# A change to a kernel

A Trainium2 kernel in raw Bass. Each change is traced through the code before it is run; then its result is given, and at the end why.

## The inputs

From the reference program:

~~~python
kernel_name = 'mk_audio_tower_d1_tok_audfeat2048_r4_898000'
~~~

The reference program's inputs, by name, type and shape:

~~~text
x: float32 [64, 750, 1]
L0_tok_W: float32 [512, 128]
L0_tok_b: float32 [512]
L0_attn_Wq: float32 [512, 2048]
L0_attn_bq: float32 [2048]
L0_attn_Wk: float32 [512, 2048]
L0_attn_bk: float32 [2048]
L0_attn_Wv: float32 [512, 2048]
L0_attn_bv: float32 [2048]
L0_attn_Wo: float32 [2048, 512]
L0_attn_bo: float32 [512]
L0_ffn_gate_w: float32 [2816, 512]
L0_ffn_down_w: float32 [512, 1408]
L0_ffn_gate_norm_w: float32 [512]
L0_ffn_down_norm_w: float32 [1408]
~~~

## The kernel

This version passes the check below. Parts that the changes do not touch are left out, as marked.

~~~python
from contextlib import ExitStack
import numpy as np
import concourse.bass as bass
from concourse import mybir
F32 = mybir.dt.float32
F32R = mybir.dt.float32r
BF16 = mybir.dt.bfloat16
ALU = mybir.AluOpType
ACT = mybir.ActivationFunctionType
AX = mybir.AxisListType
P = 128
B, SEQ = 64, 750
PATCH = 128
HOP = PATCH // 2
T = (SEQ - PATCH) // HOP + 1
N = B * T
NT = N // P
D = 512
KT = D // P
H = 16
DH = 128
PAIRS = H // 2
INTER = 1408
FT = INTER // P
EPS = 1e-5
SCALE = float(np.float32(1.0) / np.sqrt(np.float32(DH)))
MAGIC = 12582912.0
MASKED = -1.0e30
UNIT = 1024
GATE_UNITS = FT
DOWN_UNITS = (FT + 1) // 2
HALF_B = B // 2
GROUPS = (12, 10, 10)
GROUP_OFF = (0, 12, 22)
ROWS = tuple(T * g for g in GROUPS)
PACKED = (0, ROWS[0], ROWS[0] + ROWS[1])
# ... lines 37 to 48 stand in the diff
        n = np.arange(T * nb)
        t, b = n // nb, n % nb
        ok = (b[:, None] == b[None, :]) & (t[None, :] <= t[:, None])
        m[:T * nb, g, :T * nb] = np.where(ok, 0.0, MASKED)
    return m.reshape(R, 3 * R)
def build(nc, x, tok_w, tok_b, wq, bq, wk, bk, wv, bv, wo, bo, gate_w, down_w, gate_g, down_g, mask, ident, out):
    with ExitStack() as ctx:
        def sb(name, shape, dt=F32):
            return ctx.enter_context(nc.sbuf_tensor(name, shape, dt))
        def sem(name):
            return ctx.enter_context(nc.semaphore(name))
        acc = ctx.enter_context(nc.psum_tensor("acc", [P, NT, D], F32))
        ring = ctx.enter_context(nc.psum_tensor("ring", [P, 3, 512], F32))
        ring16 = ring[:, :, :].bitcast(BF16)
# ... lines 63 to 65 left out
        ones = sb("ones", [P, P])
# ... lines 67 to 70 left out
        res_b = sb("res_b", [2, D])
# ... lines 72 to 76 left out
        rstd_all = sb("rstd_all", [P, N])
        rstd_group = sb("rstd_group", [R, 6])
# ... lines 79 to 82 left out
        wq_sb = sb("wq_sb", [P, 2, KT, 2 * DH])
        fold_q = sb("fold_q", [P, 2, 2, P + 2])
        queries = sb("queries", [P, T * H * B])
        wkv_sb = sb("wkv_sb", [P, 2, KT, 2 * DH])
        wk_sb, wv_sb = wkv_sb[:, 0, :, :], wkv_sb[:, 1, :, :]
# ... lines 88 to 90 left out
        fold = sb("fold", [P, 2, 2, P + 2])
# ... lines 92 to 96 left out
        v_pair = sb("v_pair", [R, 6, 2 * DH])
# ... lines 98 to 103 left out
        o_lo = sb("o_lo", [P, 2, N], F32R)
        gate_raw = sb("gate_raw", [P, GATE_UNITS, UNIT])
        down_raw = sb("down_raw", [P, FT * D])
        tern = wq_sb[:, :, :, :].rearrange("p a k n -> p (a k n)").bitcast(BF16)[:, 0:3 * UNIT]\
# ... lines 108 to 114 stand in the diff
        w_deq = sb("w_deq", [P, 2])
        pt_raw = queries[:, 0:N]
        w_t = queries[:, 1024:1024 + D]
        h_emb = queries[:, 2048:2048 + NT * D].rearrange("p (t d) -> p t d", d=D)
        scaled = queries[:, 5120:5120 + N].rearrange("p (t d) -> p t d", d=P)
        diag = queries[:, 6144:6144 + N].rearrange("p (t d) -> p t d", d=P)
        patches = queries[:, 6784:6784 + N].rearrange("p (t d) -> p t d", d=P)
        tok_wb = queries[:, 7424:7424 + KT * (P + 2)].rearrange("p (k s) -> p k s", k=KT)
# ... lines 123 to 129 stand in the diff
            v = queries[:, taken[0]:taken[0] + words]
            taken[0] += words
# ... lines 132 to 148 left out
        ld_x, ld_id, ld_tokw, ld_tokb, ld_mask, ld_bias, ld_rows = (sem(f"ld_{n}") for n in (
            "x", "id", "tokw", "tokb", "mask", "bias", "rows"))
        ld_wq = [sem(f"ld_wq{n}") for n in range(2)]
        ld_wk, ld_wv, ld_wo = (sem(f"ld_{n}") for n in ("wk", "wv", "wo"))
        ld_gate, ld_down, st_out = sem("ld_gate"), sem("ld_down"), sem("st_out")
        ring_clear, const_sb, neg_half_sb, row_sum_set, wdeq_sb = (
            sem(n) for n in ("ring_clear", "const_sb", "neg_half_sb", "row_sum_set", "wdeq_sb"))
        w_turned, pt_turned, tok_mean, emb_ready, emb_opened, bias_turned, scaled_turned, rstd_spread, rstd_turned = (
            sem(n) for n in ("w_turned", "pt_turned", "tok_mean", "emb_ready", "emb_opened", "bias_turned", "scaled_turned",
                             "rstd_spread", "rstd_turned"))
        wt_emb_sb, pt_raw_sb, centred_sb, h_emb_sb, stats_sb, moments_sb, var_sb, rstd_sb = (
            sem(n) for n in ("wt_emb_sb", "pt_raw_sb", "centred_sb", "h_emb_sb", "stats_sb", "moments_sb",
                             "var_sb", "rstd_sb"))
        scaled_sb, diag_sb, pt_hi_sb, pt_lo_sb, rstd_all_sb, rstd_group_sb, bias_sb, id16_sb, mask_sb = (
            sem(n) for n in ("scaled_sb", "diag_sb", "pt_hi_sb", "pt_lo_sb", "rstd_all_sb", "rstd_group_sb",
                             "bias_sb", "id16_sb", "mask_sb"))
        foldq_ready, foldq_sb, turnq_ready, aqhi_sb, aqlo_sb, q_ready, q_biased, q_sb = (sem(n) for n in (
            "foldq_ready", "foldq_sb", "turnq_ready", "aqhi_sb", "aqlo_sb", "q_ready", "q_biased", "q_sb"))
        s_ready, max_sb, exp_sb, inv_sb, probs_sb, t_ready, t_sb = (sem(n) for n in (
            "s_ready", "max_sb", "exp_sb", "inv_sb", "probs_sb", "t_ready", "t_sb"))
        o_ready, ohi_sb, olo_sb, proj_done = (sem(n) for n in ("o_ready", "ohi_sb", "olo_sb", "proj_done"))
        foldk_ready, foldv_ready, foldk_sb, foldv_sb, turn_ready, ahi_sb, alo_sb, bv_ready, bv_sb = (
            sem(n) for n in ("foldk_ready", "foldv_ready", "foldk_sb", "foldv_sb", "turn_ready", "ahi_sb",
# ... lines 172 to 179 stand in the diff
        qt_ready, qt_sb, glu_ready, silu_sb, hid_sb, hid_sq_sb, hid_g_sb = (sem(n) for n in (
            "qt_ready", "qt_sb", "glu_ready", "silu_sb", "hid_sb", "hid_sq_sb", "hid_g_sb"))
        hid_ms_sb, hid_norm_sb, hid_scale_sb, hid_v_sb, hid_q_sb, ht_ready, ht_sb, down_ready, result_sb = (
            sem(n) for n in ("hid_ms_sb", "hid_norm_sb", "hid_scale_sb", "hid_v_sb", "hid_q_sb", "ht_ready",
                             "ht_sb", "down_ready", "result_sb"))
        rstd_packed_sb, ptg_sb, ld_norms, acc_final = (sem(n) for n in ("rstd_packed_sb", "ptg_sb", "ld_norms", "acc_final"))
        def tb(ap, b0, nb):
            return ap.rearrange("p (t b) -> p t b", b=B)[:, :, b0:b0 + nb]
        def group_b0(half, g):
            return half * HALF_B + GROUP_OFF[g]
        def packed(half, g):
            return slice(half * HALF_N + PACKED[g], half * HALF_N + PACKED[g] + ROWS[g])
        def chunk(i, n):
            return bass.ds(i * 2 * DH, 2 * DH) if not isinstance(i, int) else slice(i * 2 * DH, (i + 1) * 2 * DH)
        def span(start, size):
            return slice(start, start + size) if isinstance(start, int) else bass.ds(start, size)
# ... lines 196 to 253 left out
        def _(pe):
            read = {bank: (ring_clear, 1) for bank in range(3)}
            def take(bank, then_read):
                pe.wait_ge(*read[bank])
                read[bank] = then_read
                return ring[:, bank, :]
# ... lines 260 to 263 left out
            def folding(dst, w):
                for n in range(2):
                    for k in range(KT):
# ... lines 267 to 272 stand in the diff
            for k in range(KT):
                m = pe.transpose(r[:, k * P:(k + 1) * P], tok_wb[:, k, 0:P], id32[:, :])
# ... lines 275 to 288 left out
            for t in range(NT):
                pe.matmul(acc[:, t, :], pt_raw[:, t * P:(t + 1) * P], w_t, start=True, stop=True)\
                    .then_inc(emb_ready, 1)
# ... lines 292 to 304 stand in the diff
                for t in tiles:
                    m = pe.transpose(r[:, (t % 4) * P:(t % 4 + 1) * P], scaled[:, t, :], id32[:, :])
                m.then_inc(scaled_turned, 1)
            pe.wait_ge(diag_sb, NT)
            for bank, tiles in ((1, range(4)), (2, range(4, NT))):
                r = take(bank, (rstd_all_sb, bank))
# ... lines 311 to 331 stand in the diff
                pe.wait_ge(foldq_sb, p + 1)
# ... lines 333 to 339 stand in the diff
                for q in range(4):
                    r = take(QBANK[f"q{q}"], (q_biased, 4 * p + (q + 1)))
# ... lines 342 to 348 stand in the diff
                read.update({QBANK[f"q{q}"]: (q_biased, 8 * i + (q - 3)) for q in (1, 2, 3)})
                for n in range(2):
                    q_step(i, n)
# ... lines 352 to 365 stand in the diff
                pe.wait_ge(foldv_sb, p + 1)
                for n in range(4):
                    m = pe.transpose(r[:, n * P:(n + 1) * P], fold[:, n // 2, n % 2, 0:P], id32[:, :])
# ... lines 369 to 375 left out
            def keys(p, n):
                r = take(BANK[f"k{n}"], (k_biased, 4 * p + (n + 1)))
                if n == 0:
                    pe.wait_ge(ahi_sb, p + 1)
                    pe.wait_ge(alo_sb, p + 1)
                cols = slice(n % 2 * TH, (n % 2 + 1) * TH)
                split_mm(r[:, 0:TH], a_hi[:, n // 2, :], a_lo[:, n // 2, :], pt_hi[:, cols], pt_lo[:, cols])\
                    .then_inc(k_ready, 1)
            def values(p, n):
                r = take(BANK[f"v{n}"], (v_sb, 3 * p + (n + 1)))
                hi, lo = (a[:, 2:4, :].rearrange("p h d -> p (h d)") for a in (a_hi, a_lo))
                for gi in range(2 * n, 2 * n + 2):
                    half, g = divmod(gi, 3)
                    m = split_mm(r[0:ROWS[g], gi % 2 * 2 * DH:(gi % 2 + 1) * 2 * DH],
                                 ptg_hi[:, packed(half, g)], ptg_lo[:, packed(half, g)], hi, lo)
                m.then_inc(v_ready, 1)
# ... lines 392 to 410 left out
            def weigh(i, u):
                head, half = divmod(u, 2)
                r = take(BANK[f"o{u}"], (olo_sb, 4 * i + (u + 1)))
                pe.wait_ge(t_sb, 4 * i + (u + 1))
                if u == 0:
                    pe.wait_ge(v_sb, 3 * i + 3)
                o = r[:, 0:HALF_N].rearrange("p (t b) -> p t b", b=HALF_B)
                for g, nb in enumerate(GROUPS):
                    m = pe.matmul(o[:, :, GROUP_OFF[g]:GROUP_OFF[g] + nb],
# ... lines 420 to 425 stand in the diff
                    pe.wait_ge(wolo_sb, i + 1)
                cols = slice(t * P, (t + 1) * P)
                return split_mm(acc[:, t, :], o_hi[:, head, cols], o_lo[:, head, cols],
                                wo_hi[:, head, :], wo_lo[:, head, :], start=False, stop=stop)
            def turn_gate(n, count):
                take(BANK[f"w{n}"], (wt_sb, count))
                pe.wait_ge(tern_sb, count)
                for j in range(8):
                    k, r = divmod(j, 2)
                    m = pe.transpose(ring16[:, BANK[f"w{n}"], j * P:(j + 1) * P],
                                     tern[:, n, r * D + k * P:r * D + (k + 1) * P], id16[:, :])
                m.then_inc(wt_ready, 1)
            def turn_down(count, width=2 * P):
                take(BANK["w2"], (wt_sb, count))
                pe.wait_ge(tern_sb, count)
                for j in range(KT * width // P):
                    f, k = divmod(j, KT)
# ... lines 443 to 494 stand in the diff
            pe.wait_ge(ptg_sb, 12)
            for n in range(3):
                values(0, n)
            pe.wait_ge(mask_sb, 1)
            pe.wait_ge(id16_sb, 1)
            step(0, first=True)
            step(1)
# ... lines 502 to 522 stand in the diff
                for head in range(2):
                    m = project(PAIRS - 1, head, t, stop=head == 1)
# ... lines 525 to 581 left out
        def _(act):
            def copy(dst, src, scale=1.0, bias=0.0):
                return act.activation(dst, src, ACT.Copy, scale=scale, bias=bias)
            for bank, cols in ((1, slice(0, 4 * P)), (2, slice(4 * P, N))):
                act.wait_ge(pt_turned, bank)
                copy(pt_raw[:, cols], ring[:, bank, 0:cols.stop - cols.start]).then_inc(pt_raw_sb, 1)
            act.wait_ge(bias_turned, 1)
# ... lines 589 to 594 stand in the diff
            for bank, cols in ((1, slice(0, 4 * P)), (2, slice(4 * P, N))):
                act.wait_ge(rstd_spread, bank)
                copy(rstd_all[:, cols], ring[:, bank, 0:cols.stop - cols.start]).then_inc(rstd_all_sb, 1)
            def keep_fold_q(p, n):
                act.wait_ge(foldq_ready, p + 1)
                copy(fold_q[:, n, :, :], ring[:, QBANK["fold_q"], 0:2 * (P + 2)].rearrange("p (c s) -> p c s", c=2))\
                    .then_inc(foldq_sb, 1)
            def q_step(i, n, last=False, first=False):
                p = 2 * i + n
                act.wait_ge(turnq_ready, p + 1)
                copy(a_hi[:, 0:2, :], ring[:, QBANK["turn_q"], 0:2 * P].rearrange("p (c s) -> p c s", c=2))\
                    .then_inc(aqhi_sb, 1)
                if not last:
                    if not first:
                        act.wait_ge(q_sb, 4 * p)
                    keep_fold_q(p + 1, 1 - n)
                for q in range(4):
                    act.wait_ge(q_ready, 4 * p + (q + 1))
                    c = 2 * p + q // 2
# ... lines 614 to 620 stand in the diff
            with act.Fori(1, PAIRS // 2 - 1) as i:
                for n in range(2):
                    q_step(i, n)
            for n in range(2):
                q_step(PAIRS // 2 - 1, n, last=n == 1)
            def keep_fold(p, n):
                act.wait_ge((foldk_ready, foldv_ready)[n], p + 1)
                copy(fold[:, n, :, :], ring[:, BANK[("fold_k", "fold_v")[n]], 0:2 * (P + 2)]
                     .rearrange("p (c s) -> p c s", c=2), scale=(SCALE, 1.0)[n]).then_inc((foldk_sb, foldv_sb)[n], 1)
            def keep_turned(p):
                act.wait_ge(turn_ready, p + 1)
                copy(a_hi[:, :, :], ring[:, BANK["turn"], :].rearrange("p (c s) -> p c s", c=4)).then_inc(ahi_sb, 1)
            def keep_bias_v(p, first=False):
                act.wait_ge(bv_ready, p + 1)
                if not first:
                    act.wait_ge(v_sb, 3 * p)
                copy(bias_v_all[:, :], ring[0:R, BANK["bias_v"], 0:2 * DH]).then_inc(bv_sb, 1)
            def keep_keys(p, n, first=False):
                bias = bias_cols[:, H + n // 2:H + n // 2 + 1] if first else pair_bias[:, 0, n // 2:n // 2 + 1]
                if n == 0 and not first:
                    act.wait_ge(pairb_sb, 2 * p)
                act.wait_ge(k_ready, 4 * p + (n + 1))
                act.activation(k_pair[:, n // 2, n % 2 * TH:(n % 2 + 1) * TH], ring[:, BANK[f"k{n}"], 0:TH],
                               ACT.Identity, bias=bias).then_inc(k_biased, 1)
            def exponentials(i, u):
                act.wait_ge(max_sb, 4 * i + (u + 1))
                for g, rows in enumerate(ROWS):
                    e = act.activation(probs[0:rows, u, g * R:g * R + rows],
                                       ring[0:rows, BANK[f"s{u}"], g * R:g * R + rows], ACT.Exp,
                                       bias=neg_max[0:rows, u, g:g + 1], accum_out=row_sum[0:rows, u, g:g + 1])
                e.then_inc(exp_sb, 1)
            def keep_turned_probs(i, u):
                act.wait_ge(t_ready, 4 * i + (u + 1))
                copy(probs_t[:, u, :], ring[0:R, BANK[f"t{u}"], 0:HALF_N]).then_inc(t_sb, 1)
            def keep_weighted(i, u):
                head, half = divmod(u, 2)
# ... lines 657 to 659 left out
                act.activation(tb(o_hi[:, head, :], half * HALF_B, HALF_B),
                               ring[:, BANK[f"o{u}"], 0:HALF_N].rearrange("p (t b) -> p t b", b=HALF_B),
                               ACT.Identity, bias=pair_bias[:, 1, head:head + 1]).then_inc(ohi_sb, 1)
            def split_wo(i, first=False):
                act.wait_ge(ld_wo, 16 * i + 16)
# ... lines 665 to 671 stand in the diff
                    keep_fold(i + 1, 0)
                exponentials(i, 2)
# ... lines 674 to 708 stand in the diff
            keep_bias_v(0, first=True)
# ... lines 710 to 726 stand in the diff
                copy(dst, values, bias=-MAGIC).then_inc(rounded_sem, 1)
            def keep_residual(t):
                act.wait_ge(acc_final, t + 1)
                copy(h2[:, t, :], acc[:, t, :]).then_inc(h2_sb, 1)
# ... lines 731 to 765 left out
        def _(pool):
# ... lines 767 to 785 left out
            def take_biases(i):
                for n, col in enumerate((H + 2 * i + 2, 2 * H + 2 * i)):
                    pool.tensor_copy(pair_bias[:, n, :], bias_cols[:, span(col, 2)]).then_inc(pairb_sb, 1)
# ... lines 789 to 792 left out
            pool.wait_ge(q_sb, 4 * PAIRS)
            take_queries(0)
            take_biases(0)
            split_wo(0)
            pool.wait_ge(s_ready, 4)
# ... lines 798 to 807 stand in the diff
                pool.wait_ge(ms_sem, n + 1)
                pool.tensor_tensor(c["norm"][:, n:n + 1], c["ms"][:, n:n + 1], neg_half[:, 0:1], ALU.pow)\
                    .then_inc(norm_sem, 1)
            def weigh_hidden(t):
                pool.wait_ge(hid_sq_sb, t + 1)
                pool.tensor_scalar(c_hid["ms"][:, t:t + 1], c_hid["sq"][:, t:t + 1], 1.0 / INTER, EPS,
                                   ALU.mult, ALU.add).then_inc(hid_ms_sb, 1)
# ... lines 815 to 824 left out
        def _(dve):
# ... lines 826 to 845 left out
            for t in range(NT):
                dve.wait_ge(stats_sb, t + 1)
                dve.bn_aggr(moments[:, t, :], stats[:, t, :]).then_inc(moments_sb, 1)
            dve.wait_ge(moments_sb, NT)
            dve.tensor_scalar(var_eps[:, :], moments[:, :, 1], EPS, None, ALU.add).then_inc(var_sb, 1)
# ... lines 851 to 856 left out
            for n, (bank, cols) in enumerate(((2, slice(0, 4 * P)), (0, slice(4 * P, N)))):
# ... lines 858 to 871 stand in the diff
                p = 2 * i + n
                dve.wait_ge(aqhi_sb, p + 1)
                dve.tensor_tensor(a_lo[:, 0:2, :], ring[:, QBANK["turn_q"], 0:2 * P].rearrange("p (c s) -> p c s", c=2),
                                  a_hi[:, 0:2, :].bitcast(F32), ALU.subtract).then_inc(aqlo_sb, 1)
                for q in range(4):
                    dve.wait_ge(q_biased, 4 * p + (q + 1))
                    t0 = q % 2 * (T // 2)
                    dst = q_chunk(2 * p + q // 2, t0)
                    dve.scalar_tensor_tensor(dst, rstd_all[:, t0 * B:t0 * B + TH].rearrange("p (t b) -> p t b", b=B),
                                             fold_q[:, n, q // 2, P:P + 1], dst, ALU.mult, ALU.add).then_inc(q_sb, 1)
# ... lines 882 to 884 left out
            def turned_rest(p):
                dve.wait_ge(ahi_sb, p + 1)
                dve.tensor_tensor(a_lo[:, :, :], ring[:, BANK["turn"], :].rearrange("p (c s) -> p c s", c=4),
                                  a_hi[:, :, :].bitcast(F32), ALU.subtract).then_inc(alo_sb, 1)
            def finish_keys(p, n):
                cols = slice(n % 2 * TH, (n % 2 + 1) * TH)
                dst = k_pair[:, n // 2, cols]
                dve.wait_ge(k_biased, 4 * p + (n + 1))
                dve.scalar_tensor_tensor(dst, rstd_all[:, cols], fold[:, 0, n // 2, P:P + 1], dst, ALU.mult, ALU.add)\
                    .then_inc(k_sb, 1)
            def finish_values(p, n):
                if n == 0:
                    dve.wait_ge(bv_sb, p + 1)
                dve.wait_ge(v_ready, 3 * p + (n + 1))
                for gi in range(2 * n, 2 * n + 2):
                    rows = ROWS[gi % 3]
                    m = dve.scalar_tensor_tensor(v_pair[0:rows, gi, :], bias_v_all[0:rows, :], rstd_group[0:rows, gi:gi + 1],
                                                 ring[0:rows, BANK[f"v{n}"], gi % 2 * 2 * DH:(gi % 2 + 1) * 2 * DH],
                                                 ALU.mult, ALU.add)
                m.then_inc(v_sb, 1)
# ... lines 905 to 916 left out
            def weighted_rest(i, u):
                head, half = divmod(u, 2)
                dve.wait_ge(ohi_sb, 4 * i + (u + 1))
                dve.scalar_tensor_tensor(tb(o_lo[:, head, :], half * HALF_B, HALF_B),
                                         ring[:, BANK[f"o{u}"], 0:HALF_N].rearrange("p (t b) -> p t b", b=HALF_B),
# ... lines 922 to 928 stand in the diff
                maxima(i, 2)
                normalise(i, 1)
# ... lines 931 to 987 stand in the diff
                m = dve.tensor_scalar(w_mean[:, n:n + 1], ring[:, BANK["w0"], n:n + 1], 1.0 / size, 1e-5,
                                      ALU.mult, ALU.max)
            m.then_inc(mean_sb, 1)
# ... lines 991 to 1009 stand in the diff
                dve.bn_aggr(moments2[:, t, :], stats2[:, t, :]).then_inc(stats2_sb, 1)
                dve.wait_ge(stats2_sb, t + 1)
                dve.tensor_scalar(c_in["ms"][:, t:t + 1], moments2[:, t, 1:2], 1.0 + EPS, EPS * EPS,
                                  ALU.mult, ALU.add).then_inc(in_ms_sb, 1)
# ... lines 1014 to 1018 left out
                dve.tensor_scalar(col["scale"], col["inv"], col["norm"], 127.0, ALU.mult, ALU.mult)\
# ... lines 1020 to 1101 left out
~~~

## The check

Each version is built for the chip and then run in the instruction-level simulator with its race detector on. The run must end, and the outputs must be finite and agree with the reference within bounds. A version can fail by a data race, a semaphore race, a deadlock, NaN or inf, wrong values, a read of memory that it has not written, or a refusal by the build. The simulator fills memory that was never written with NaN and refuses most reads of bytes that still belong to an earlier tile. The race detector takes semaphore waits and drains, with what follows from them, as order. Queue order serves between TensorE's matmuls and transposes, except in the row-tile case below; on another engine it does not order a compute instruction's write after an earlier compute instruction's read, whatever the distance. It also counts as data races, when nothing orders them, two engines on one PSUM bank and 32-partition quadrant, reads included; two matmuls from different row tiles of one tiling mode into one bank and quadrant; and two Pool instructions in which different Q7 cores both read or both write the same 16 partitions, the cores being counted from each operand's start partition. A wait on an engine's compute instruction covers its earlier compute instructions. Most reads of SBUF or PSUM bytes last written under another tensor's name are refused, padding included.

## Change 1, to the kernel above

~~~diff
--- before.py
+++ after.py
@@ -37,12 +37,13 @@
 R = ROWS[0]
 HALF_N = T * HALF_B
 TH = N // 2
-STEP = ("s0", "s1", "fold_k", "s2", "s3", "fold_v", "t0", "t1", "turn", "t2", "t3", "bias_v",
-        "o0", "o1", "k0", "o2", "o3", "k1", "k2", "k3", "v0", "v1", "v2", "w0", "w1", "w2")
+STEP = ("s0", "s1", "fold_k", "s2", "s3", "fold_v", "t0", "t1", "turn", "t2", "t3", "bias_v", "o0", "o1",
+        "k0", "k1", "k2", "k3", "o2", "v0", "o3", "v1", "w0", "v2", "w1", "w2")
 BANK = {use: n % 3 for n, use in enumerate(STEP)}
 QSTEP = ("turn_q", "fold_q", "q0", "q1", "q2", "q3")
 QBANK = {use: n % 3 for n, use in enumerate(QSTEP)}
 UNITS_FROM = 2
+ACT_MAGNITUDES = 8
 def causal_mask():
     m = np.full((R, 3, R), MASKED, np.float32)
     for g, nb in enumerate(GROUPS):
@@ -108,7 +109,7 @@
             .rearrange("p (u n) -> p u n", n=UNIT)
         gate_t = gate_raw[:, :, :].rearrange("p u n -> p (u n)").bitcast(BF16)[:, 0:GATE_UNITS * UNIT]
         down_t = down_raw[:, :].bitcast(BF16)[:, 0:FT * D]
-        abs_sums = sb("abs_sums", [P, 6])
+        abs_sums = sb("abs_sums", [P, GATE_UNITS + DOWN_UNITS])
         abs_two = sb("abs_two", [P, 2])
         w_mean = sb("w_mean", [P, 2])
         w_scale = sb("w_scale", [P, 2])
@@ -123,7 +124,7 @@
         mask32 = queries[0:R, 7944:7944 + 3 * R]
         bias_rows = queries[0:3 * H, 8304:8304 + P]
         mean_w = queries[:, 8432:8432 + P]
-        rstd_packed = queries[0:1, 8560:8560 + N]
+        rstd_packed = v_pair[0:1, :, :].rearrange("p g d -> p (g d)")[:, 0:N]
         taken = [0]
         def in_queries(cols, dt=F32):
             words = cols if dt == F32 else cols // 2
@@ -172,8 +173,8 @@
                              "alo_sb", "bv_ready", "bv_sb"))
         k_ready, k_biased, k_sb, v_ready, v_sb = (sem(n) for n in ("k_ready", "k_biased", "k_sb", "v_ready", "v_sb"))
         qpair_sb, pairb_sb, wohi_sb, wolo_sb = (sem(n) for n in ("qpair_sb", "pairb_sb", "wohi_sb", "wolo_sb"))
-        abs_sb, abs_two_sb, sums_ready, mean_sb, clip_sb, wscale_sb, scaled_w, tern_sb, wt_ready, wt_sb = (
-            sem(n) for n in ("abs_sb", "abs_two_sb", "sums_ready", "mean_sb", "clip_sb", "wscale_sb",
+        abs_sb, abs_act_sb, abs_two_sb, sums_ready, mean_sb, clip_sb, wscale_sb, scaled_w, tern_sb, wt_ready, wt_sb = (
+            sem(n) for n in ("abs_sb", "abs_act_sb", "abs_two_sb", "sums_ready", "mean_sb", "clip_sb", "wscale_sb",
                              "scaled_w", "tern_sb", "wt_ready", "wt_sb"))
         h2_sb, chain, stats2_sb, in_ms_sb, in_norm_sb, in_scale_sb, in_v_sb, q_in_sb, in_deq_sb = (sem(n) for n in (
             "h2_sb", "chain", "stats2_sb", "in_ms_sb", "in_norm_sb", "in_scale_sb", "in_v_sb", "q_in_sb", "in_deq_sb"))
@@ -267,6 +268,10 @@
                         m = pe.matmul(dst[:, n * (P + 2):(n + 1) * (P + 2)], w[:, k, n * DH:(n + 1) * DH],
                                       centred[:, k, :], start=(k == 0), stop=(k == KT - 1))
                 return m
+            def fold_queries(p, i, half):
+                r = take(QBANK["fold_q"], (foldq_sb, p + 1))
+                pe.wait_ge(ld_wq[half], 16 * i + 16)
+                folding(r, wq_sb[:, half, :, :]).then_inc(foldq_ready, 1)
             pe.wait_ge(ld_id, 16)
             pe.wait_ge(ld_tokw, 32)
             r = take(0, (wt_emb_sb, 1))
@@ -292,13 +297,12 @@
             r = take(1, (bias_sb, 3))
             pe.wait_ge(ld_bias, 48)
             pe.transpose(r[:, 0:3 * H], bias_rows[:, :], id32[0:3 * H, 0:3 * H]).then_inc(bias_turned, 1)
-            pe.wait_ge(stats_sb, NT)
-            for t in range(NT):
+            pe.wait_ge(centred_sb, 1)
+            fold_queries(0, 0, 0)
+            for t in range(NT):
+                pe.wait_ge(stats_sb, t + 1)
                 pe.matmul(acc[:, t, :], pt_raw[:, t * P:(t + 1) * P], w_t, start=True, stop=False)\
                     .then_inc(emb_opened, 1)
-            pe.wait_ge(ld_rows, 32)
-            for t in range(NT):
-                pe.matmul(acc[:, t, :], ones[0:2, :], res_b[:, :], start=False, stop=False)
             pe.wait_ge(scaled_sb, NT)
             for bank, tiles in ((2, range(4)), (0, range(4, NT))):
                 r = take(bank, (pt_lo_sb, 1 if bank == 2 else 2))
@@ -311,21 +315,16 @@
                 for t in tiles:
                     m = pe.matmul(r[:, (t % 4) * P:(t % 4 + 1) * P], ones[:, :], diag[:, t, :], start=True, stop=True)
                 m.then_inc(rstd_spread, 1)
-            r = take(0, (rstd_group_sb, 1))
-            pe.wait_ge(rstd_packed_sb, 6)
-            for half in range(2):
-                for g, nb in enumerate(GROUPS):
-                    n = 3 * half + g
-                    m = pe.matmul(r[0:T * nb, 2 * n:2 * n + 2], rstd_packed[:, packed(half, g)],
-                                  ones[0:1, 0:2], start=True, stop=True)
-            m.then_inc(rstd_turned, 1)
-            pe.wait_ge(centred_sb, 1)
             pe.wait_ge(pt_hi_sb, 2)
             pe.wait_ge(pt_lo_sb, 2)
-            def fold_queries(p, i, half):
-                r = take(QBANK["fold_q"], (foldq_sb, p + 1))
-                pe.wait_ge(ld_wq[half], 16 * i + 16)
-                folding(r, wq_sb[:, half, :, :]).then_inc(foldq_ready, 1)
+            def fold_k(p):
+                r = take(BANK["fold_k"], (foldk_sb, p + 1))
+                pe.wait_ge(ld_wk, 16 * p + 16)
+                folding(r, wk_sb[:, :, :]).then_inc(foldk_ready, 1)
+            def fold_v(p):
+                r = take(BANK["fold_v"], (foldv_sb, p + 1))
+                pe.wait_ge(ld_wv, 16 * p + 16)
+                folding(r, wv_sb[:, :, :]).then_inc(foldv_ready, 1)
             def q_step(i, n, last=False):
                 p = 2 * i + n
                 r = take(QBANK["turn_q"], (aqlo_sb, p + 1))
@@ -333,7 +332,10 @@
                 for c in range(2):
                     m = pe.transpose(r[:, c * P:(c + 1) * P], fold_q[:, n, c, 0:P], id32[:, :])
                 m.then_inc(turnq_ready, 1)
-                if not last:
+                if last:
+                    fold_k(0)
+                    fold_v(0)
+                else:
                     fold_queries(p + 1, i + n, 1 - n)
                 pe.wait_ge(aqhi_sb, p + 1)
                 pe.wait_ge(aqlo_sb, p + 1)
@@ -342,7 +344,6 @@
                     cols = slice(q % 2 * TH, (q % 2 + 1) * TH)
                     split_mm(r[:, 0:TH], a_hi[:, q // 2, :], a_lo[:, q // 2, :], pt_hi[:, cols], pt_lo[:, cols])\
                         .then_inc(q_ready, 1)
-            fold_queries(0, 0, 0)
             for n in range(2):
                 q_step(0, n)
             with pe.Fori(1, PAIRS // 2 - 1) as i:
@@ -352,14 +353,6 @@
             read.update({QBANK[f"q{q}"]: (q_biased, 4 * (PAIRS - 3) + q + 1) for q in (1, 2, 3)})
             for n in range(2):
                 q_step(PAIRS // 2 - 1, n, last=n == 1)
-            def fold_k(p):
-                r = take(BANK["fold_k"], (foldk_sb, p + 1))
-                pe.wait_ge(ld_wk, 16 * p + 16)
-                folding(r, wk_sb[:, :, :]).then_inc(foldk_ready, 1)
-            def fold_v(p):
-                r = take(BANK["fold_v"], (foldv_sb, p + 1))
-                pe.wait_ge(ld_wv, 16 * p + 16)
-                folding(r, wv_sb[:, :, :]).then_inc(foldv_ready, 1)
             def turn_folds(p):
                 r = take(BANK["turn"], (alo_sb, p + 1))
                 pe.wait_ge(foldk_sb, p + 1)
@@ -420,6 +413,9 @@
                                   v_pair[0:ROWS[g], 3 * half + g, head * DH:(head + 1) * DH],
                                   probs_t[0:ROWS[g], u, PACKED[g]:PACKED[g] + ROWS[g]], start=True, stop=True)
                 m.then_inc(o_ready, 1)
+            def spread_biases(t):
+                pe.wait_ge(ld_rows, 32)
+                return pe.matmul(acc[:, t, :], ones[0:2, :], res_b[:, :], start=False, stop=False)
             def project(i, head, t, stop=False):
                 if head == 0 and t == 0:
                     pe.wait_ge(olo_sb, 4 * i + 4)
@@ -443,52 +439,72 @@
                     m = pe.transpose(ring16[:, BANK["w2"], j * P:(j + 1) * P],
                                      tern[:, 2, k * width + f * P:k * width + (f + 1) * P], id16[:, :])
                 m.then_inc(wt_ready, 1)
-            def step(i, first=False, last=False):
-                left = [] if first else [(h, t) for h in range(2) for t in range(NT)]
-                def projections(k):
+            def step(i, first=False, last=False, units=False):
+                if first:
+                    left = [(spread_biases, t) for t in range(NT)]
+                else:
+                    left = [(project, i - 1, h, t) for h in range(2) for t in range(NT)]
+                def residual(k=1):
                     for _ in range(min(k, len(left))):
-                        m = project(i - 1, *left.pop(0))
-                        if not left:
+                        product, *which = left.pop(0)
+                        m = product(*which)
+                        if not left and not first:
                             m.then_inc(proj_done, 1)
                 scores(i, 0)
-                projections(1)
                 scores(i, 1)
-                projections(1)
                 if not last:
                     fold_k(i + 1)
                 scores(i, 2)
-                projections(1)
                 scores(i, 3)
-                projections(1)
+                residual()
                 if not last:
                     fold_v(i + 1)
-                projections(1)
+                residual()
                 turn_probs(i, 0)
-                projections(1)
+                residual()
                 turn_probs(i, 1)
                 if not last:
                     turn_folds(i + 1)
-                projections(1)
+                residual()
                 turn_probs(i, 2)
-                projections(1)
+                residual()
                 turn_probs(i, 3)
                 if not last:
                     spread_bias_v(i + 1)
-                projections(2)
                 weigh(i, 0)
+                residual()
                 weigh(i, 1)
-                if not last:
-                    keys(i + 1, 0)
+                residual()
+                if last:
+                    residual(3)
+                    weigh(i, 2)
+                    weigh(i, 3)
+                    turn_gate(0, 3 * (i - UNITS_FROM) + 1)
+                    turn_down(3 * (i - UNITS_FROM) + 2, width=P)
+                    return
+                for n in range(3):
+                    keys(i + 1, n)
+                    residual()
+                keys(i + 1, 3)
                 weigh(i, 2)
+                values(i + 1, 0)
                 weigh(i, 3)
-                if not last:
-                    for n in range(1, 4):
-                        keys(i + 1, n)
-                    for n in range(3):
-                        values(i + 1, n)
-            fold_k(0)
-            fold_v(0)
+                values(i + 1, 1)
+                if units:
+                    turn_gate(0, 3 * (i - UNITS_FROM) + 1)
+                values(i + 1, 2)
+                if units:
+                    turn_gate(1, 3 * (i - UNITS_FROM) + 2)
+                    turn_down(3 * (i - UNITS_FROM) + 3)
             turn_folds(0)
+            r = take(BANK["bias_v"] - 1, (rstd_group_sb, 1))
+            pe.wait_ge(rstd_packed_sb, 6)
+            for half in range(2):
+                for g, nb in enumerate(GROUPS):
+                    n = 3 * half + g
+                    m = pe.matmul(r[0:T * nb, 2 * n:2 * n + 2], rstd_packed[:, packed(half, g)],
+                                  ones[0:1, 0:2], start=True, stop=True)
+            m.then_inc(rstd_turned, 1)
             spread_bias_v(0)
             for n in range(4):
                 keys(0, n)
@@ -502,21 +518,16 @@
             r = take(BANK["w0"], (mean_sb, 1))
             pe.wait_ge(abs_two_sb, 2)
             pe.matmul(r[:, 0:2], ones[:, :], abs_two[:, :], start=True, stop=True).then_inc(sums_ready, 1)
-            def units(i):
-                for n in range(2):
-                    turn_gate(n, 3 * (i - UNITS_FROM) + (n + 1))
-                turn_down(3 * (i - UNITS_FROM) + 3)
-            step(UNITS_FROM)
-            units(UNITS_FROM)
+            def filled_before(i):
+                read.update({BANK[f"w{n}"]: (wt_sb, 3 * (i - UNITS_FROM) + (n - 2)) for n in (1, 2)})
+                read[BANK["v2"]] = (v_sb, 3 * i + 3)
+            step(UNITS_FROM, units=True)
             with pe.Fori(UNITS_FROM + 1, PAIRS - 1) as i:
-                read.update({BANK[f"w{n}"]: (wt_sb, 3 * (i - UNITS_FROM) + (n - 2)) for n in range(3)})
-                step(i)
-                units(i)
+                filled_before(i)
+                step(i, units=True)
+            filled_before(PAIRS - 1)
+            step(PAIRS - 1, last=True)
             turned = 3 * (PAIRS - 1 - UNITS_FROM)
-            read.update({BANK[f"w{n}"]: (wt_sb, turned + n - 2) for n in range(3)})
-            step(PAIRS - 1, last=True)
-            turn_gate(0, turned + 1)
-            turn_down(turned + 2, width=P)
             pe.wait_ge(olo_sb, 4 * PAIRS)
             pe.wait_ge(wolo_sb, PAIRS)
             for t in range(NT):
@@ -589,6 +600,9 @@
             for n in range(3):
                 copy(bias_cols[:, n * H:(n + 1) * H], ring[:, 1, n * H:(n + 1) * H], scale=SCALE if n == 1 else 1.0)\
                     .then_inc(bias_sb, 1)
+            act.wait_ge(foldq_ready, 1)
+            copy(fold_q[:, 0, :, :], ring[:, QBANK["fold_q"], 0:2 * (P + 2)].rearrange("p (c s) -> p c s", c=2))\
+                .then_inc(foldq_sb, 1)
             for n, (bank, cols) in enumerate(((2, slice(0, 4 * P)), (0, slice(4 * P, N)))):
                 act.wait_ge(scaled_turned, n + 1)
                 copy(pt_hi[:, cols], ring[:, bank, 0:cols.stop - cols.start]).then_inc(pt_hi_sb, 1)
@@ -614,7 +628,6 @@
                     t0 = q % 2 * (T // 2)
                     act.activation(q_chunk(c, t0), ring[:, QBANK[f"q{q}"], 0:TH].rearrange("p (t b) -> p t b", b=B),
                                    ACT.Identity, bias=bias_cols[:, span(c, 1)]).then_inc(q_biased, 1)
-            keep_fold_q(0, 0)
             act.wait_ge(bias_sb, 3)
             q_step(0, 0, first=True)
             q_step(0, 1)
@@ -665,7 +678,23 @@
                 if not first:
                     act.wait_ge(proj_done, i)
                 copy(wo_hi[:, :, :], wo_sb[:, :, :]).then_inc(wohi_sb, 1)
-            def step(i, first=False, last=False):
+            def magnitudes(n):
+                if n > 0:
+                    act.wait_ge(abs_act_sb, n)
+                act.activation(tern[:, 0, :], gate_raw[:, n, :], ACT.Abs, accum_out=abs_sums[:, n:n + 1])\
+                    .then_inc(abs_act_sb, 1)
+            def scale_gate(u):
+                copy(gate_raw[:, span(u, 1), :], gate_raw[:, span(u, 1), :], scale=w_scale[:, 0:1], bias=MAGIC)\
+                    .then_inc(scaled_w, 1)
+            def scale_down(u, width=UNIT):
+                unit = down_raw[:, span(u * UNIT, width)]
+                copy(unit, unit, scale=w_scale[:, 1:2], bias=MAGIC).then_inc(scaled_w, 1)
+            def step(i, first=False, last=False, extra=()):
+                extra = list(extra)
+                def fill_in():
+                    if extra:
+                        work, *which = extra.pop(0)
+                        work(*which)
                 exponentials(i, 0)
                 exponentials(i, 1)
                 if not last:
@@ -674,35 +703,30 @@
                 exponentials(i, 3)
                 if not last:
                     keep_fold(i + 1, 1)
+                fill_in()
                 keep_turned_probs(i, 0)
                 keep_turned_probs(i, 1)
                 if not last:
                     keep_turned(i + 1)
+                fill_in()
                 keep_turned_probs(i, 2)
                 keep_turned_probs(i, 3)
                 if not last:
                     keep_bias_v(i + 1)
+                fill_in()
                 keep_weighted(i, 0)
                 keep_weighted(i, 1)
                 if not last:
-                    keep_keys(i + 1, 0)
+                    for n in range(4):
+                        keep_keys(i + 1, n)
                 keep_weighted(i, 2)
                 keep_weighted(i, 3)
                 if not first:
                     split_wo(i)
-                if not last:
-                    for n in range(1, 4):
-                        keep_keys(i + 1, n)
-            def scale_gate(u):
-                copy(gate_raw[:, span(u, 1), :], gate_raw[:, span(u, 1), :], scale=w_scale[:, 0:1], bias=MAGIC)\
-                    .then_inc(scaled_w, 1)
-            def scale_down(u, width=UNIT):
-                unit = down_raw[:, span(u * UNIT, width)]
-                copy(unit, unit, scale=w_scale[:, 1:2], bias=MAGIC).then_inc(scaled_w, 1)
-            def units(i):
-                for n in range(2):
-                    scale_gate(2 * (i - UNITS_FROM) + n)
-                scale_down(i - UNITS_FROM)
+                fill_in()
+            def scalings(i):
+                g, d = 2 * (i - UNITS_FROM), i - UNITS_FROM
+                return (scale_gate, g), (scale_gate, g + 1), (scale_down, d)
             keep_fold(0, 0)
             keep_fold(0, 1)
             keep_turned(0)
@@ -710,17 +734,14 @@
             for n in range(4):
                 keep_keys(0, n, first=True)
             split_wo(0, first=True)
-            step(0, first=True)
-            step(1)
+            act.wait_ge(ld_gate, 16 * GATE_UNITS)
+            step(0, first=True, extra=[(magnitudes, n) for n in range(4)])
+            step(1, extra=[(magnitudes, n) for n in range(4, ACT_MAGNITUDES)])
             act.wait_ge(wscale_sb, 1)
-            units(UNITS_FROM)
-            step(UNITS_FROM)
+            step(UNITS_FROM, extra=scalings(UNITS_FROM))
             with act.Fori(UNITS_FROM + 1, PAIRS - 1) as i:
-                units(i)
-                step(i)
-            scale_gate(GATE_UNITS - 1)
-            scale_down(DOWN_UNITS - 1, UNIT // 2)
-            step(PAIRS - 1, last=True)
+                step(i, extra=scalings(i))
+            step(PAIRS - 1, last=True, extra=((scale_gate, GATE_UNITS - 1), (scale_down, DOWN_UNITS - 1, UNIT // 2)))
             def quantise(dst, values, scale, scaled_sem, rounded_sem, count):
                 copy(values, values, scale=scale, bias=MAGIC).then_inc(scaled_sem, 1)
                 act.wait_ge(scaled_sem, count)
@@ -798,10 +819,12 @@
             take_queries(1)
             with pool.Fori(1, PAIRS - 1) as i:
                 pool.wait_ge(s_ready, 4 * i + 4)
+                pool.wait_ge(olo_sb, 4 * i)
                 take_biases(i)
                 take_queries(i + 1)
                 split_wo(i)
             pool.wait_ge(s_ready, 4 * PAIRS)
+            pool.wait_ge(olo_sb, 4 * (PAIRS - 1))
             take_biases(PAIRS - 1)
             split_wo(PAIRS - 1)
             def inverse_norm(c, n, ms_sem, norm_sem):
@@ -858,14 +881,6 @@
                 dve.wait_ge(pt_hi_sb, n + 1)
                 dve.tensor_tensor(pt_lo[:, cols], ring[:, bank, 0:cols.stop - cols.start],
                                   pt_hi[:, cols].bitcast(F32), ALU.subtract).then_inc(pt_lo_sb, 1)
-            dve.wait_ge(rstd_all_sb, 2)
-            for half in range(2):
-                for g, nb in enumerate(GROUPS):
-                    dve.tensor_copy(rstd_packed[:, packed(half, g)].rearrange("p (t b) -> p t b", b=nb),
-                                    tb(rstd_all[0:1, :], group_b0(half, g), nb)).then_inc(rstd_packed_sb, 1)
-            dve.wait_ge(rstd_turned, 1)
-            dve.tensor_copy(rstd_group[:, :], ring[0:R, 0, 0:12].rearrange("p (g a) -> p g a", a=2)[:, :, 0])\
-                .then_inc(rstd_group_sb, 1)
             dve.wait_ge(ld_mask, 16)
             dve.tensor_copy(mask16[:, :], mask32[:, :]).then_inc(mask_sb, 1)
             def q_step(i, n):
@@ -922,7 +937,32 @@
                                          pair_bias[:, 1, head:head + 1],
                                          tb(o_hi[:, head, :], half * HALF_B, HALF_B).bitcast(F32),
                                          ALU.add, ALU.subtract).then_inc(olo_sb, 1)
-            def step(i, last=False):
+            def magnitudes(u, size=UNIT):
+                src = gate_raw[:, u, :] if u < GATE_UNITS else down_raw[:, (u - GATE_UNITS) * UNIT:][:, 0:size]
+                dve.tensor_reduce(abs_sums[:, u:u + 1], src, AX.X, ALU.add, apply_absolute_value=True)\
+                    .then_inc(abs_sb, 1)
+            def ternary(n, src, dst, count):
+                dve.wait_ge(scaled_w, count)
+                dve.tensor_scalar(dst, src, MAGIC, 1.0, ALU.subtract, ALU.min).then_inc(tern_sb, 1)
+            def keep_turned_unit(n, dst, count, cols=UNIT):
+                dve.wait_ge(wt_ready, count)
+                dve.tensor_scalar(dst, ring16[:, BANK[f"w{n}"], 0:cols], -1.0, None, ALU.max).then_inc(wt_sb, 1)
+            def ternaries(i):
+                c = 3 * (i - UNITS_FROM)
+                return ((ternary, 0, gate_raw[:, span(2 * (i - UNITS_FROM), 1), :], tern[:, 0:1, :], c + 1),
+                        (ternary, 1, gate_raw[:, span(2 * (i - UNITS_FROM) + 1, 1), :], tern[:, 1:2, :], c + 2),
+                        (ternary, 2, down_raw[:, span((i - UNITS_FROM) * UNIT, UNIT)], tern[:, 2, :], c + 3))
+            def turned_units(i):
+                c = 3 * (i - UNITS_FROM)
+                return ((keep_turned_unit, 0, gate_t[:, span(2 * (i - UNITS_FROM) * UNIT, UNIT)], c + 1),
+                        (keep_turned_unit, 1, gate_t[:, span((2 * (i - UNITS_FROM) + 1) * UNIT, UNIT)], c + 2),
+                        (keep_turned_unit, 2, down_t[:, span((i - UNITS_FROM) * UNIT, UNIT)], c + 3))
+            def step(i, last=False, extra=(), turned=()):
+                extra, turned = list(extra), list(turned)
+                def fill_in(queue):
+                    if queue:
+                        work, *which = queue.pop(0)
+                        work(*which)
                 maxima(i, 0)
                 maxima(i, 1)
                 normalise(i, 0)
@@ -931,57 +971,43 @@
                 maxima(i, 3)
                 normalise(i, 2)
                 normalise(i, 3)
+                fill_in(extra)
                 if not last:
                     turned_rest(i + 1)
+                fill_in(extra)
+                fill_in(extra)
                 weighted_rest(i, 0)
                 weighted_rest(i, 1)
-                if not last:
-                    finish_keys(i + 1, 0)
+                if last:
+                    weighted_rest(i, 2)
+                    weighted_rest(i, 3)
+                    fill_in(turned)
+                    fill_in(turned)
+                    return
+                for n in range(4):
+                    finish_keys(i + 1, n)
                 weighted_rest(i, 2)
+                finish_values(i + 1, 0)
                 weighted_rest(i, 3)
-                if not last:
-                    for n in range(1, 4):
-                        finish_keys(i + 1, n)
-                    for n in range(3):
-                        finish_values(i + 1, n)
-            gate_flat = gate_raw[:, :, :].rearrange("p u n -> p (u n)")
-            magnitude_parts = [gate_flat[:, a * UNIT:b * UNIT] for a, b in ((0, 3), (3, 6), (6, 9), (9, GATE_UNITS))]\
-                + [down_raw[:, 0:3 * UNIT], down_raw[:, 3 * UNIT:FT * D]]
-            def magnitudes(n):
-                dve.tensor_reduce(abs_sums[:, n:n + 1], magnitude_parts[n], AX.X, ALU.add, apply_absolute_value=True)\
-                    .then_inc(abs_sb, 1)
-            def ternary(n, src, dst, count):
-                dve.wait_ge(scaled_w, count)
-                dve.tensor_scalar(dst, src, MAGIC, 1.0, ALU.subtract, ALU.min).then_inc(tern_sb, 1)
-            def keep_turned_unit(n, dst, count, cols=UNIT):
-                dve.wait_ge(wt_ready, count)
-                dve.tensor_scalar(dst, ring16[:, BANK[f"w{n}"], 0:cols], -1.0, None, ALU.max).then_inc(wt_sb, 1)
-            def make_ternary(i):
-                c = 3 * (i - UNITS_FROM)
-                for n in range(2):
-                    ternary(n, gate_raw[:, span(2 * (i - UNITS_FROM) + n, 1), :], tern[:, n:n + 1, :], c + (n + 1))
-                ternary(2, down_raw[:, span((i - UNITS_FROM) * UNIT, UNIT)], tern[:, 2, :], c + 3)
-            def keep_units(i):
-                c = 3 * (i - UNITS_FROM)
-                for n in range(2):
-                    keep_turned_unit(n, gate_t[:, span((2 * (i - UNITS_FROM) + n) * UNIT, UNIT)], c + (n + 1))
-                keep_turned_unit(2, down_t[:, span((i - UNITS_FROM) * UNIT, UNIT)], c + 3)
-            turned_rest(0)
-            for n in range(4):
-                finish_keys(0, n)
+                finish_values(i + 1, 1)
+                fill_in(turned)
+                finish_values(i + 1, 2)
+                fill_in(turned)
+                fill_in(turned)
+                fill_in(extra)
+                fill_in(extra)
             for n in range(3):
                 finish_values(0, n)
             dve.wait_ge(ld_gate, 16 * GATE_UNITS)
+            dve.wait_ge(ld_down, 16 * DOWN_UNITS)
             dve.wait_ge(row_sum_set, 1)
-            step(0)
-            for n in range(4):
-                magnitudes(n)
-            step(1)
-            dve.wait_ge(ld_down, 16 * DOWN_UNITS)
-            for n in range(4, 6):
-                magnitudes(n)
-            dve.wait_ge(abs_sb, 6)
-            for n, parts in enumerate((slice(0, 4), slice(4, 6))):
+            units = [(magnitudes, u) for u in range(ACT_MAGNITUDES, GATE_UNITS + DOWN_UNITS - 1)]
+            units.append((magnitudes, GATE_UNITS + DOWN_UNITS - 1, UNIT // 2))
+            step(0, extra=units[0:4])
+            step(1, extra=units[4:])
+            dve.wait_ge(abs_sb, len(units))
+            dve.wait_ge(abs_act_sb, ACT_MAGNITUDES)
+            for n, parts in enumerate((slice(0, GATE_UNITS), slice(GATE_UNITS, None))):
                 dve.tensor_reduce(abs_two[:, n:n + 1], abs_sums[:, parts], AX.X, ALU.add).then_inc(abs_two_sb, 1)
             dve.wait_ge(sums_ready, 1)
             for n, size in enumerate((2 * INTER * D, INTER * D)):
@@ -991,19 +1017,17 @@
             dve.wait_ge(mean_sb, 1)
             dve.reciprocal(w_scale[:, :], w_mean[:, :]).then_inc(wscale_sb, 1)
             dve.tensor_scalar(w_deq[:, :], w_mean[:, :], 1.0 / 127.0, None, ALU.mult).then_inc(wdeq_sb, 1)
-            make_ternary(UNITS_FROM)
-            step(UNITS_FROM)
-            keep_units(UNITS_FROM)
+            step(UNITS_FROM, extra=ternaries(UNITS_FROM), turned=turned_units(UNITS_FROM))
             with dve.Fori(UNITS_FROM + 1, PAIRS - 1) as i:
-                make_ternary(i)
-                step(i)
-                keep_units(i)
+                step(i, extra=ternaries(i), turned=turned_units(i))
             c = 3 * (PAIRS - 1 - UNITS_FROM)
-            ternary(0, gate_raw[:, GATE_UNITS - 1:GATE_UNITS, :], tern[:, 0:1, :], c + 1)
-            ternary(2, down_raw[:, (DOWN_UNITS - 1) * UNIT:], tern[:, 2, 0:UNIT // 2], c + 2)
-            step(PAIRS - 1, last=True)
-            keep_turned_unit(0, gate_t[:, (GATE_UNITS - 1) * UNIT:GATE_UNITS * UNIT], c + 1)
-            keep_turned_unit(2, down_t[:, (DOWN_UNITS - 1) * UNIT:FT * D], c + 2, cols=UNIT // 2)
+            step(PAIRS - 1, last=True, extra=(
+                (ternary, 0, gate_raw[:, GATE_UNITS - 1:GATE_UNITS, :], tern[:, 0:1, :], c + 1),
+                (ternary, 2, down_raw[:, (DOWN_UNITS - 1) * UNIT:], tern[:, 2, 0:UNIT // 2], c + 2),
+            ), turned=(
+                (keep_turned_unit, 0, gate_t[:, (GATE_UNITS - 1) * UNIT:GATE_UNITS * UNIT], c + 1),
+                (keep_turned_unit, 2, down_t[:, (DOWN_UNITS - 1) * UNIT:FT * D], c + 2, UNIT // 2),
+            ))
             def input_stats(t):
                 dve.wait_ge(h2_sb, t + 1)
                 linked(dve.bn_stats(stats2[:, t, :], h2[:, t, :]))
~~~

### Trace

**Step 1. Hunks in order.**
- Constants: `STEP` reordered and `ACT_MAGNITUDES = 8` added; this affects the `BANK` map over ring banks 0..2.
- `abs_sums` goes from [P, 6] to [P, GATE_UNITS + DOWN_UNITS] = [P, 17].
- `rstd_packed` moves from `queries` to row 0 of `v_pair`, 640 of 1536 columns.
- New semaphore `abs_act_sb`.
- PE: `fold_queries` defined earlier. `fold_queries(0, 0, 0)` now runs ahead of the `emb_opened` matmuls. Those wait `stats_sb` t+1 each. The `ones`/`res_b` matmuls leave the prelude.
- PE: the `rstd_turned` block leaves the prelude (bank 0). `fold_k` and `fold_v` are defined earlier.
- PE `q_step`: with `last`, it calls `fold_k(0)` and `fold_v(0)` before the q products.
- PE: `spread_biases` added. `step` is reordered with `residual` and units inside. The `rstd_turned` block now follows `turn_folds(0)`, on bank `BANK["bias_v"] - 1`.
- PE: `filled_before` replaces the per-trip `read.update`.
- ACT: `fold_q` copy 0 moves before the `pt_hi` copies and `keep_fold_q(0, 0)` is removed. `magnitudes` and the scalings move into `step`.
- Pool: waits on `olo_sb` added before `take_biases`.
- DVE: the `rstd_packed` and `rstd_group` copies are removed. `step` gets extras. `turned_rest(0)` and the four `finish_keys(0, n)` are removed from after the definitions. Magnitudes are split with ACT.

**Step 2. Early `fold_queries(0, 0, 0)`.** `QBANK` gives turn_q 0, fold_q 1, q0 2, q1 0, q2 1, q3 2. The take of bank 1 waits for `(bias_sb, 3)`, set by the preceding `take(1, (bias_sb, 3))`, so ACT has finished reading the bias transposes. The new `read[1]` is `(foldq_sb, 1)`. ACT makes that increment straight after the three bias copies, before it waits on `scaled_turned`. The later rstd spread into bank 1 therefore waits for ACT's copy. `centred_sb` is waited for first. Its producer is left out, so its place relative to `stats_sb` cannot be traced.

**Step 3. `emb_opened` matmuls, `stats_sb` t+1 each.** NT = 5, and `acc[:, t, :]` is one 2 KiB bank per t. The matmul of tile t touches bank t only, while the statistics of later tiles concern other banks. Whether another engine reads `acc` here stands in left-out lines.

**Step 4. First q_step after the removal of the rstd_group take.** turn_q takes bank 0, whose reader is now `(pt_lo_sb, 2)`. DVE subtracts from bank 0 for its second `pt_lo`, after waiting for ACT's second `pt_hi`. That covers both readers. Does DVE still see `rstd_all` finished without `dve.wait_ge(rstd_all_sb, 2)`? Its q_step waits for `q_biased`, an ACT increment issued after both `rstd_all` copies, and a wait covers earlier ACT instructions. Is the scratch `mask32` in `queries` read by DVE before ACT fills queries? `dve.tensor_copy(mask16...)` precedes DVE's `aqlo_sb` increment, PE waits for `aqlo_sb` before q products, and ACT waits for `q_ready`. That order is complete.

**Step 5. Last q_step on PE, p = 7 (PAIRS = 8).** New `BANK`: s0 0, s1 1, fold_k 2, s2 0, s3 1, fold_v 2. Both folds use bank 2. PE's order with `last`:
1. Take bank 0 for turn_q, transposes, `turnq_ready` = 8.
2. `fold_k(0)`: take bank 2 waits for `q_biased` of the previous step's q3, which is met. `read[2]` becomes `(foldk_sb, 1)`, then matmuls and `foldk_ready` = 1.
3. `fold_v(0)`: `take(BANK["fold_v"], (foldv_sb, 1))` runs `pe.wait_ge(foldk_sb, 1)`.
4. Only afterwards the four q products with `q_ready` 29..32.

Who raises `foldk_sb`? Only ACT's `keep_fold(p, 0)` in the printed code. ACT's order in `q_step(PAIRS // 2 - 1, 1, last=True)`: wait `turnq_ready` 8, copy `a_hi`, skip `keep_fold_q` since `if not last` is false, then `act.wait_ge(q_ready, 4 * p + (q + 1))` = 29. The diff puts no `keep_fold(0, 0)` into that function. It stays a context line after the whole q phase, where `keep_fold` is defined.

So ACT waits for `q_ready` ≥ 29, which PE issues after `fold_v(0)`. PE waits for `foldk_sb` ≥ 1, which ACT issues after `q_ready` 32. This is a cycle.

**Step 6. Can it be escaped?** Does `q_ready` reach 29 otherwise? Steps p = 0..6 give 28 increments. Is `foldk_sb` raised at another place? `foldk_sb` rises by one per pair from `keep_fold`, and PE's `pe.wait_ge(foldk_sb, p + 1)` pattern needs exactly that count. The before version had `fold_k(0)`, `fold_v(0)` after the q products, so ACT had moved on. The added `if last:` branch makes the cycle regardless of timing.

**Step 7. Removed DVE block.** PE now waits `pe.wait_ge(rstd_packed_sb, 6)` after `turn_folds(0)`. The six `tensor_copy` lines with `.then_inc(rstd_packed_sb, 1)` were deleted from DVE, and no added line carries them. The copy with `rstd_group_sb` is gone too, though `finish_values` reads `rstd_group`. The DVE tail also loses `turned_rest(0)`, so `alo_sb` never reaches 1 and PE's next take of bank 2 in `spread_bias_v(0)` would stall. The `finish_keys(0, n)` calls, which raise `k_sb` for pair 0, are gone as well. The header arithmetic agrees: -858,14 becomes +881,6, and the following offsets leave no room for hidden additions. This is a second certain stall, met later than step 5.

**Step 8. Remaining places.** The `ACT.Abs` writes into `tern[:, 0, :]`, a part of the `wq_sb` bytes, come after the q phase. The new Pool waits `olo_sb` 4i ask for values weighted in pair i-1. Neither is reached. The larger `abs_sums` adds 11 columns × 4 = 44 bytes per partition.

**Step 9. Weighing.** No race was found in the printed lines up to the last q_step; unseen lines around `centred_sb` leave a small doubt. The cycle PE (`foldk_sb` ≥ 1) and ACT (`q_ready` ≥ 29) holds on every schedule, with the missing `rstd_packed_sb` increments as a second stop behind it. The forecast is a deadlock.

Verdict before the run: it deadlocks (chance of passing: 2 in 100).

### Result

The version deadlocked.

~~~text
DeadlockException: Deadlock detected!
simulate(): machine quiescent with 29 timeline(s) still parked — deadlock:
  core 0 I-129: parked on SemWait { wait: SyncWait { sync_type: semaphore, id: 166, ant_name: Some("foldv_ready"), wait_mode: sem_ge_reg, wait_value: None, wait_reg: Some("SP_SP___fori_115_i_snap_118") }, receive_overhead_ns: 0 }
  core 0 I-1947: parked on SemWait { wait: SyncWait { sync_type: semaphore, id: 151, ant_name: Some("q_ready"), wait_mode: sem_ge_imm, wait_value: Some(29), wait_reg: None }, receive_overhead_ns: 8 }
  core 0 I-2447: parked on SemWait { wait: SyncWait { sync_type: semaphore, id: 153, ant_name: Some("q_sb"), wait_mode: sem_ge_imm, wait_value: Some(32), wait_reg: None }, receive_overhead_ns: 35 }
[cut]
~~~

## Trying a fix

Step 5 found it: I-1947 is ACT at `q_ready` 29, behind PE's `fold_v(0)`, which needs `foldk_sb`; I-2447 likely is Pool at `q_sb` 32. The message is cut. Step 7's deletions need mending too: ACT must keep both folds early, DVE must regain its pair-0 work.

~~~diff
--- before.py
+++ after.py
@@ -614,4 +614,8 @@
                 copy(fold_q[:, n, :, :], ring[:, QBANK["fold_q"], 0:2 * (P + 2)].rearrange("p (c s) -> p c s", c=2))\
                     .then_inc(foldq_sb, 1)
+            def keep_fold(p, n):
+                act.wait_ge((foldk_ready, foldv_ready)[n], p + 1)
+                copy(fold[:, n, :, :], ring[:, BANK[("fold_k", "fold_v")[n]], 0:2 * (P + 2)]
+                     .rearrange("p (c s) -> p c s", c=2), scale=(SCALE, 1.0)[n]).then_inc((foldk_sb, foldv_sb)[n], 1)
             def q_step(i, n, last=False, first=False):
                 p = 2 * i + n
@@ -623,4 +627,7 @@
                         act.wait_ge(q_sb, 4 * p)
                     keep_fold_q(p + 1, 1 - n)
+                else:
+                    keep_fold(0, 0)
+                    keep_fold(0, 1)
                 for q in range(4):
                     act.wait_ge(q_ready, 4 * p + (q + 1))
@@ -637,8 +644,4 @@
             for n in range(2):
                 q_step(PAIRS // 2 - 1, n, last=n == 1)
-            def keep_fold(p, n):
-                act.wait_ge((foldk_ready, foldv_ready)[n], p + 1)
-                copy(fold[:, n, :, :], ring[:, BANK[("fold_k", "fold_v")[n]], 0:2 * (P + 2)]
-                     .rearrange("p (c s) -> p c s", c=2), scale=(SCALE, 1.0)[n]).then_inc((foldk_sb, foldv_sb)[n], 1)
             def keep_turned(p):
                 act.wait_ge(turn_ready, p + 1)
@@ -728,6 +731,4 @@
                 g, d = 2 * (i - UNITS_FROM), i - UNITS_FROM
                 return (scale_gate, g), (scale_gate, g + 1), (scale_down, d)
-            keep_fold(0, 0)
-            keep_fold(0, 1)
             keep_turned(0)
             keep_bias_v(0, first=True)
@@ -997,4 +998,15 @@
                 fill_in(extra)
                 fill_in(extra)
+            dve.wait_ge(rstd_all_sb, 2)
+            for half in range(2):
+                for g, nb in enumerate(GROUPS):
+                    dve.tensor_copy(rstd_packed[:, packed(half, g)].rearrange("p (t b) -> p t b", b=nb),
+                                    tb(rstd_all[0:1, :], group_b0(half, g), nb)).then_inc(rstd_packed_sb, 1)
+            turned_rest(0)
+            dve.wait_ge(rstd_turned, 1)
+            dve.tensor_copy(rstd_group[:, :], ring[0:R, BANK["bias_v"] - 1, 0:12]
+                            .rearrange("p (g a) -> p g a", a=2)[:, :, 0]).then_inc(rstd_group_sb, 1)
+            for n in range(4):
+                finish_keys(0, n)
             for n in range(3):
                 finish_values(0, n)
~~~

ACT now raises `foldk_sb` and `foldv_sb` before it waits for `q_ready` 29, so PE reaches the last products. DVE again supplies six `rstd_packed_sb`, `alo_sb`, `rstd_group_sb` and four `k_sb`; the group copy reads bank 1, as the moved matmuls write it. PE's wait for `rstd_group_sb` also orders `finish_values`. Left-out lines keep some risk: the early wait for `ld_down`, the place of `centred_sb`, 44 more bytes. On balance a pass is likely. Chance of passing: 82 in 100.

The patched version passed the check.

The run confirms the cycle's cure and the restored DVE work together, in the simulator only, as the patched version was not run on a chip; neither half was run alone. Both early folds are needed, since q0 takes bank 2 behind `foldv_sb`. Nothing of the change is given up: `dve.wait_ge(rstd_all_sb, 2)` is already covered by the `q_biased` waits. That `ld_down` and `centred_sb` carry risk was a guess at left-out lines.

## Why change 1 failed

The deciding rule is that an engine blocked on a wait issues nothing behind it. The code shows both halves of the cycle; the printed part of the message shows only ACT's, at `q_ready` 29, and PE's wait for `foldk_sb` follows from the code. Before the change, PE issued the last four q products ahead of `fold_k(0)` and `fold_v(0)`, so ACT's later `keep_fold` calls were in time. DVE's own lines raised what PE waited for. A chip would hang too: the Trainium skill's page on debugging hangs names unsatisfiable semaphore waits as a usual cause.

The trace in hindsight. The forecast was right. Steps 5 and 6 decided it and hold, the count of 28 included.

Step 7's second stop is real in the code, though the failing run stopped before it. The patched version restores the `rstd_packed_sb` and `rstd_group_sb` increments, `turned_rest(0)` and the four `finish_keys(0, n)`.

Steps 2 and 3 left open the producer of `centred_sb` and other readers of `acc`, both in left-out lines. The pass settles these for the simulator only.

To carry over. When a producer's call is moved ahead of other products on one engine, and its ring bank is taken again before or for those products, check that the engine that empties the bank does so before it waits for them. When a block is removed from one engine, list each semaphore it raised and look for another increment.
